# A change to a kernel

A Trainium2 kernel in raw Bass. Each change is traced through the code before it is run; then its result is given, and at the end why.

## The kernel

This version passes the check below. Parts that the changes do not touch are left out, as marked.

~~~python
from contextlib import ExitStack
import numpy as np
import concourse.bass as bass
from concourse import mybir
F32 = mybir.dt.float32
BF16 = mybir.dt.bfloat16
I32 = mybir.dt.int32
U16 = mybir.dt.uint16
ALU = mybir.AluOpType
ACT = mybir.ActivationFunctionType
AX = mybir.AxisListType
RMAX = bass.bass_isa.ReduceOp.max
ds = bass.ds
P = 128
NO_NODE = 1 << 20
GROUP = 4
# ... lines 17 to 22 stand in the diff
    t = -(-(ew + nb - 1) // P) * P
    return nb, nb * P, ew, t
def wait(eng, s, value):
    if not (isinstance(value, int) and value <= 0):
        eng.wait_ge(s, value)
def wait_apart(eng, s, value):
    if not (isinstance(value, int) and value <= 0):
        eng.wait_ge(s, value)
# ... lines 31 to 45 stand in the diff
    NB, NP, EW, T = sizes(n_nodes, n_edges)
    D = x.shape[1]
    H, C = att_src.shape
    MUL = w1_s.shape[0]
    NBAS = fc_w1.shape[0]
    HW = D + H
    WR = D + 4
    OR = D + 1
    NG, NU, NC = T // GROUP, T // PAIR, T // P
    NQ = -(-NC // 4)
    SLOPE, EPS = 0.2, 1e-5
    S8, S64 = float(1 / np.sqrt(float(NBAS))), float(1 / np.sqrt(float(MUL)))
    INV_SQRT3 = 0.5773502691896258
    assert NP <= 1 << 16 and D == 256 and H * C == D and MUL == C == 64 and NBAS == 8 and NB <= P and D == 4 * MUL
    def dram(name, shape, dt):
        return nc.dram_tensor(name, shape, dt).ap()
    h_tab = dram("h_tab", [NP, HW], F32)
# ... lines 63 to 69 stand in the diff
        def sb(name, shape, dt=F32):
            return ctx.enter_context(nc.sbuf_tensor(name, shape, dt))
        def sem(name):
            return ctx.enter_context(nc.semaphore(name))
        def sems(prefix, names):
            return [sem(f"{prefix}_{n}") for n in names.split()]
        PS = ctx.enter_context(nc.psum_tensor("PS", [P, 8, 512], F32))
        ident = sb("ident", [P, P])
# ... lines 78 to 84 stand in the diff
        rank_top = sb("rank_top", [P, 1])
        w2m = sb("w2m", [P, 5 * MUL])
        gfull = sb("gfull", [P, D])
        srcF = sb("srcF", [P, T])
        valid = sb("valid", [P, T], BF16)
# ... lines 90 to 96 left out
        big = sb("big", [P, BIG])
        ACC = BIG - NB * HW
        TABLES = 2 * EW + 2 * T + 4 * NC * P
        assert ACC * NB >= 0 and TABLES <= NB * HW and (3 * D // 2 - HW) * NB <= ACC
# ... lines 101 to 108 stand in the diff
            used[name] = at + n
            assert used[name] <= limit, (name, used[name], limit)
            return where[:, at:at + n]
        def cut(n, new_stage=False):
            return cut_of("arena", arena, ARENA, n, 0 if new_stage else None)
        def cut_b(n, new_stage=False):
            return cut_of("arena", arena, ARENA, n, B_KEPT if new_stage else None)
        def cut_a(n, new_stage=False):
            return cut_of("big", big, ACC, n, 0 if new_stage else None)
# ... lines 118 to 126 left out
        bounds = cut_a(2)
        cnt = cut_a(8)
        two = cut_a(33)
        b128 = cut_a(NC)
        tile_col = cut_a(NC)
# ... lines 132 to 138 stand in the diff
        B_KEPT = used["arena"]
        iota_n = cut(P)
        zeros = cut(ZERO * OR)[0:32, :]
        fc1 = cut(P)[0:2 * NBAS, :]
        fc2 = cut(P)
# ... lines 144 to 168 left out
        za = cut_a(2 * GROUP * H).rearrange("p (s k h) -> p s k h", s=2, k=GROUP)
        ad = cut_a(4 * GROUP * H).rearrange("p (s k h) -> p s k h", s=2, k=GROUP)
        zb = cut_a(2 * GROUP * H).rearrange("p (s k h) -> p s k h", s=2, k=GROUP)
        b_h = cut_b(TURN * D, True).rearrange("p (s d) -> p s d", s=TURN)
        b_x = cut_b(TURN * D).rearrange("p (s d) -> p s d", s=TURN)
# ... lines 174 to 180 stand in the diff
        mv = sb("mv", [P, TURN, 4])
        wt = cut(TURN * PAIR * WR, True).rearrange("p (s k d) -> p s k d", s=TURN, k=PAIR)
        c_ot = cut(2 * GROUP * P // 2).bitcast(BF16).rearrange("p (s k e) -> p s k e", s=2, k=GROUP)
        mid = cut(2 * PAIR * 6 * MUL).rearrange("p (s k c u) -> p s k c u", s=2, k=PAIR, c=6)
        midT = cut(PAIR * 3 * P).rearrange("p (k c e) -> p k c e", k=PAIR, c=3)
# ... lines 186 to 194 left out
        c_sh = sb("c_sh", [P, TURN, PAIR, 3])
        Y_BANK, T_BANK, V_BANK, SUM_BANK, S_BANK, COUNT_BANK = (0, 1), (2, 3), 4, 5, 6, 7
        o_s = PS[:, S_BANK, 0:PAIR * MUL].rearrange("p (k u) -> p k u", k=PAIR)
        o_v = PS[:, V_BANK, :].rearrange("p (k j u) -> p k j u", k=PAIR, j=4)
# ... lines 199 to 211 stand in the diff
        s_xin = sems("s_xin", "0 1")
        s_zero = sem("s_zero")
        s_hst = sems("s_hst", "0 1")
        s_hps, s_hev, s_sdin, s_sdf, s_sdst, s_sdp, s_sdT, s_amax, s_gmax, s_lg, s_self, s_acc0, s_dl = sems(
            "s", "hps hev sdin sdf sdst sdp sdT amax gmax lg self acc0 dl")
        (s_idx, s_oh, s_otp, s_ots, s_ad, s_z, s_p, s_msg, s_agg, s_acc, s_f1, s_t1, s_h1, s_f2, s_t2, s_h2, s_f3,
         s_wev) = sems("a", "idx oh otp ots ad z p msg agg acc f1 t1 h1 f2 t2 h2 f3 wev")
        slots = "0 1 2 3"
        s_hg, s_otst, s_ea, s_sh, s_wst = (sems(f"a_{n}", slots) for n in ("hg", "otst", "ea", "sh", "wst"))
        (s_rden, s_bt, s_bsum, s_bskip, s_bv, s_bm, s_be, s_belu, s_bs, s_bmv, s_brstd, s_bx1, s_bxp, s_bxT, s_by,
         s_bout, s_br, s_bmid, s_blo) = sems(
            "b", "rden t sum skip v m e elu s mv rstd x1 xp xT y out r mid lo")
        s_bin, s_bst = sems("b_in", slots), sems("b_st", slots)
        (s_cy, s_csh, s_csame, s_cix, s_cpr, s_cmid, s_ccnt, s_cnum, s_cmt, s_cmT, s_co, s_cos, s_cov, s_cturn, s_csum, s_ccmb) = sems(
# ... lines 226 to 234 stand in the diff
        LG_PARTS, LG_SELF = 10, 13
        HUGE, RANGE = 1e30, 60.0
        IN_RANGE = "both rows are clamped to their range where they are built"
# ... lines 238 to 241 left out
        x1b = x1_tab.rearrange("(b p) d -> b p d", p=P)
        def one(v, i):
            return v[ds(i, 1)].rearrange("o p d -> (o p) d")
        def when_wide(eng):
            eng.wait_ge(s_flag, 1)
# ... lines 247 to 252 left out
        def _(sp):
            loads = [0]
            def load(to, what, done=s_w):
                sp.dma_start(to, what).then_inc(done, 16)
                loads[0] += 1
# ... lines 258 to 266 left out
            def load_x(c, s, before):
                wait(sp, s_hps, before)
                sp.dma_start(x_in[:, s, :, :], xv[:, :, ds(c * (CHUNK * P), CHUNK * P)]).then_inc(s_xin[s], 16)
            for c in range(2):
# ... lines 271 to 281 stand in the diff
                load(w2m[half_no * MUL:(half_no + 1) * MUL, to * MUL:(to + 1) * MUL], w2_v[MUL:2 * MUL, :])
            for i in range(2):
                load(fc1[i * NBAS:(i + 1) * NBAS, i * MUL:(i + 1) * MUL], fc_w1)
                load(fc2[i * MUL:(i + 1) * MUL, i * MUL:(i + 1) * MUL], fc_w2)
# ... lines 286 to 299 left out
            def step_a(g, s, there):
                e = (s + 3) % TURN
                if there(g + 3):
                    wait(sp, s_f1, g)
                    sp.dma_start(eat[0:2 * NBAS, e, :], one(ea8, g + 3)).then_inc(s_ea[e], 16)
# ... lines 305 to 346 left out
            def step_c(u, s, there):
# ... lines 348 to 352 left out
                if there(u + 3):
# ... lines 354 to 356 left out
                    for k in range(PAIR):
                        sp.dma_start(wt[:, n, k, :], one(wv, w[k])).then_inc(s_cw[n], 16)
                if s % 2 == 0 and there(u):
                    wait(sp, s_csame, u)
                    sp.dma_start(c_src[:, :],
                                 src_tab[ds(u * PAIR, GROUP), :].rearrange("(o k) e -> o (k e)", o=1
                                                                          ).to_broadcast([P, GROUP * P])
                                 ).then_inc(s_cpa[s // 2], 16)
            steps(sp, NU, 4, 0, step_c)
# ... lines 366 to 381 stand in the diff
        def _(pool):
            g = nc.gpsimd
# ... lines 384 to 390 left out
            g.memset(half[:, :], -0.5).then_inc(s_iota, 1)
# ... lines 392 to 431 left out
            def step_b(b, s, there):
                n = (s + 2) % TURN
                if there(b + 2):
                    hs = b_h[:, n, :]
                    hs4 = hs.rearrange("p (h c) -> p h c", h=H)
                    wait_apart(pool, s_bin[n], landed(b + 2, n, 3))
                    g.tensor_tensor(hs4, hs4, pself[:, ds(b + 2, 1), :].rearrange("p o (h c) -> p (o h) c", c=1
                                                                                  ).to_broadcast([P, H, C]),
                                    ALU.mult).then_inc(s_bt, 1)
# ... lines 441 to 443 left out
                if there(b):
                    wait(pool, s_bmv, 3 * (b + 1))
                    g.tensor_tensor(mv[:, s, 3:4], mv[:, s, 2:3], half[:, 0:1], ALU.pow).then_inc(s_brstd, 1)
# ... lines 447 to 449 left out
            def step_c(u, s, there):
                if there(u):
                    wait_apart(pool, s_cix, 2 * (u + 1))
                    for k in range(PAIR):
                        q = s % 2 * PAIR + k
                        wait_apart(pool, s_ccmb, u + 1)
                        wait_apart(pool, s_add[q], 8 * u - 8 * (s % 2))
# ... lines 457 to 478 stand in the diff
            act.wait_ge(s_watt, 1)
            a.copy(Wx[:, :, D:], PS[:, 6, 0:4 * H].rearrange("p (k j) -> p k j", k=2)).then_inc(s_hwatt, 1)
            def evacuate_h(c, s, stored):
                wait_apart(act, s_hst[s], stored)
                for k in range(CHUNK):
                    wait_apart(act, s_hps, CHUNK * c + k + 1)
                    a.copy(h_out[:, s, k, :], PS[:, k, 0:HW]).then_inc(s_hev, 1)
# ... lines 486 to 492 left out
            for q in range(NQ):
                n = min(4, NC - 4 * q) * P
                act.wait_ge(s_sdp, q + 1)
                a.copy(srcF[:, q * 4 * P:q * 4 * P + n], PS[:, q % 2, 0:n]).then_inc(s_sdT, 1)
# ... lines 497 to 507 left out
            def step_a(g, s, there):
# ... lines 509 to 516 left out
                if there(g - 3):
                    wait(act, s_wst[o], landed(g - 7, o) if there(g - 7) else 0)
                    wait(act, s_sh[o], landed(g - 3, o))
# ... lines 520 to 528 left out
                if there(g - 1):
                    wait(act, s_f2, g)
                    wait(act, s_h2, g - 2)
                    a.activation(t2[:, m % 2, :], PS[:, 7, 0:2 * P], ACT.Tanh, scale=0.5).then_inc(s_t2, 1)
                if there(g + 1):
                    wait(act, s_f1, g + 2)
                    wait(act, s_h1, g)
                    a.activation(t1[:, n % 2, :], PS[:, 6, 0:2 * P], ACT.Tanh, scale=0.5).then_inc(s_t1, 1)
                if there(g + 1):
                    wait(act, s_otp, g + 2)
                    wait(act, s_otst[n], landed(g - 3, n) if there(g - 3) else 0)
                    wait(act, s_ad, g - 2)
# ... lines 541 to 547 stand in the diff
                    a.activation(b_e[:, n, :], b_v[:, n, :], ACT.Relu, scale=-1.0).then_inc(s_bm, 1)
                if there(b + 1):
# ... lines 550 to 559 stand in the diff
                    a.copy(b_x1T[:, m % 2, :, :], PS[:, 2, 0:256].rearrange("p (k n) -> p k n", k=2)).then_inc(s_bxT, 1)
                if there(b - 2):
                    wait(act, s_br, b - 1)
                    a.copy(y3[:, ds(b - 2, 1), 1, :].rearrange("p o d -> p (o d)"), b_r[:, s % 2, :]).then_inc(s_bmid, 1)
# ... lines 564 to 567 left out
            def step_c(u, s, there):
# ... lines 569 to 574 left out
                if there(u - 2):
# ... lines 576 to 578 left out
                    a.copy(o_sb[:, q, :, 0:MUL], o_s).then_inc(s_cos, 1)
# ... lines 580 to 582 left out
                if there(u):
                    wait(act, s_cw[s], landed(u, s, PAIR))
                    wait(act, s_cov, u - 3)
                    a.copy(c_sh[:, s, :, :], wt[:, s, :, D + 1:D + 4]).then_inc(s_csh, 1)
                if there(u - 3):
# ... lines 588 to 590 left out
                    a.copy(c_num[:, o, :, :], counts).then_inc(s_cnum, 1)
                    wait_apart(act, s_cnum, u - 2)
                    for k in range(PAIR):
                        wait(act, s_add[q + k], 8 * (u - 3) - 8 * (o % 2) - 16 if there(u - 7) else 0)
# ... lines 595 to 610 stand in the diff
            pe.wait_ge(s_const, 1)
            pe.wait_ge(s_tab, TAB_WINDOWS)
            mm(PS[0:NB, 7, 64:65], upper[0:NB, 0:NB], cnt[0:NB, 3:4], start=True, stop=True).then_inc(s_tabp, 1)
# ... lines 614 to 617 left out
            for c in range(-(-T // 512)):
                e = min(T, (c + 1) * 512)
                last = mm(PS[0:33, c, 0:e - c * 512], two[0:NB, :], stepm[:, c * 512:e], start=True, stop=True)
            last.then_inc(s_tabp, 1)
            pe.wait_ge(s_watt_in, 16 * N_W_ATT)
            for k in range(2):
                for m in range(2):
                    last = mm(PS[:, 6, k * 2 * H:(k + 1) * 2 * H], WTs[:, m, k * P:(k + 1) * P], att[:, m, :],
                              start=(m == 0), stop=(m == 1))
            last.then_inc(s_watt, 1)
            pe.wait_ge(s_hwatt, 1)
            pe.wait_ge(s_win, 1)
            def node_maps(c, s, arrived):
                pe.wait_ge(s_xin[s], arrived)
                for k in range(CHUNK):
                    wait(pe, s_hev, 2 * (CHUNK * (c - 1) + k + 1))
                    for j in range(2):
                        last = mm(PS[:, k, 0:D + 2 * H], x_in[:, s, j, k * P:(k + 1) * P], Wx[:, j, :],
# ... lines 636 to 644 left out
            for q in range(NQ):
# ... lines 646 to 648 left out
                for w, z in enumerate((sd_f[:, :, 0, :], sd_f[:, :, 1, :])):
                    for c in range(4 * q, min(4 * q + 4, NC)):
                        last = nc.tensor.transpose(PS[:, 2 * w + q % 2, c % 4 * P:(c % 4 + 1) * P], z[:, c, :],
# ... lines 652 to 655 left out
            with when_wide(pe):
                with pe.Fori(0, T) as t:
# ... lines 658 to 660 left out
                    for h in range(H):
                        last = nc.tensor.transpose(PS[:, 0, h * P:(h + 1) * P],
# ... lines 663 to 666 left out
            def step_a(g, s, there):
                n, m, p, o = (s + 1) % TURN, (s - 1) % TURN, (s - 2) % TURN, (s - 3) % TURN
                def third_layer():
                    wait(pe, s_h2, g - 2)
                    wait(pe, s_wev, 6 * (g - 3))
                    for k in range(2):
                        for i in range(2):
                            last = mm(PS[:, 4 + i, k * D:(k + 1) * D],
# ... lines 675 to 697 left out
                if there(g + 1):
                    wait(pe, s_ea[n], landed(g + 1, n))
                    wait(pe, s_h1, g + 1)
                    mm(PS[:, 6, 0:2 * P], fc1[:, :], eat[0:2 * NBAS, n, :], start=True, stop=True).then_inc(s_f1, 1)
                if there(g):
                    wait(pe, s_ots, g + 1)
                    wait(pe, s_z, 5 * (g - 1) + 1)
                    for k in range(GROUP):
                        last = mm(PS[:, 1, k * 6 * H:(k + 1) * 6 * H], ots[:, s, k, :],
                                  ac3[:, ds(b[k], 1), :, :].rearrange("p o i j -> p (o i j)"), start=True, stop=True)
                    last.then_inc(s_ad, 1)
                if there(g + 1):
                    wait(pe, s_oh, g + 2)
                    wait(pe, s_ots, g + 1)
                    for k in range(GROUP):
                        last = nc.tensor.transpose(otp[:, k, :], oh[:, n, k, :].bitcast(BF16)[:, 1::2], ident_b[:, :])
                    last.then_inc(s_otp, 1)
# ... lines 715 to 717 left out
            def step_b(b, s, there):
                m, n = (s - 1) % TURN, (s + 2) % TURN
                if there(b - 2):
                    wait(pe, s_bxT, b - 1)
# ... lines 722 to 729 stand in the diff
                    wait(pe, s_bv, b + 1)
                    mm(PS[:, n % 2, 0:D], b_xT[:, n, 0, :], skw[:, 0, :], start=True, stop=False)
                    mm(PS[:, n % 2, 0:D], b_xT[:, n, 1, :], skw[:, 1, :], start=False, stop=False)
                    mm(PS[:, n % 2, 0:D], ones[0:1, :], brow[:, :], start=False, stop=True).then_inc(s_bskip, 1)
                if there(b - 1):
                    wait(pe, s_bx1, 2 * b)
                    wait(pe, s_bxT, b - 1)
                    for j in range(2):
                        last = nc.tensor.transpose(PS[:, 2, j * P:(j + 1) * P], b_x1[:, m, j * P:(j + 1) * P], ident[:, :])
                    last.then_inc(s_bxp, 1)
            steps(pe, NB, 2, 2, step_b)
            pe.wait_ge(s_blo, NB)
            def step_c(u, s, there):
                n, m, o = (s + 1) % TURN, (s - 1) % TURN, (s - 3) % TURN
                def transpose_mid(k):
                    wait(pe, s_cmid, u)
                    wait(pe, s_cmT, PAIR * (u - 2) + k + 1)
                    for j in range(3):
                        last = nc.tensor.transpose(PS[:, T_BANK[k], j * P:(j + 1) * P],
                                                   mid[:, m % 2, k, 2 * j:2 * j + 2, :].rearrange("p c u -> p (c u)"),
                                                   ident[:, :])
                    last.then_inc(s_cmt, 1)
                def sum_equal():
# ... lines 753 to 756 left out
                    for k in range(PAIR):
                        last = mm(summed[:, k, :], same[:, o, k, :], o_sb[:, o % 2, k, :], start=True, stop=True)
                    last.then_inc(s_csum, 1)
                def count():
                    wait(pe, s_cnum, u - 3)
                    for k in range(PAIR):
                        eq = same[:, o, k, :].bitcast(BF16)[:, 1::2]
                        mm(counts[:, k, 0:1], eq, valid[:, ds((u - 3) * PAIR + k, 1)], start=True, stop=True)
                        last = mm(counts[:, k, 1:2], eq, rank_b[:, :], start=True, stop=True)
                    last.then_inc(s_ccnt, 1)
                def second_map():
                    wait(pe, s_cos, u - 1)
                    wait(pe, s_cov, u - 1)
                    for k in range(PAIR):
                        wait(pe, s_cmT, PAIR * (u - 1) + k + 1)
                        mm(o_s[:, k, :], midT[:, k, 0, :], w2m[:, 0:MUL], start=True, stop=True)
                        for j in range(2):
                            last = mm(o_v[:, k, 2 * j:2 * j + 2, :].rearrange("p j u -> p (j u)"), midT[:, k, 1 + j, :],
                                      w2m[:, (1 + 2 * j) * MUL:(3 + 2 * j) * MUL], start=True, stop=True)
                    last.then_inc(s_co, 1)
# ... lines 777 to 781 left out
                if there(u + 1):
                    if n % 2 == 0:
                        wait(pe, s_cin[n // 2], landed(u + 1, n))
                    wait(pe, s_cmid, u)
                    for k in range(PAIR):
                        for i in (2, 1, 0):
                            last = mm(PS[:, Y_BANK[n % 2], k * D:(k + 1) * D], c_ot[:, n // 2, n % 2 * PAIR + k, :],
                                      y3[:, ds(b[k], 1), i, :].rearrange("p o d -> p (o d)"),
                                      start=(i == 2), stop=(i == 0))
                    last.then_inc(s_cy, 1)
                if there(u - 3):
                    sum_equal()
                    count()
                if there(u - 1):
# ... lines 796 to 815 stand in the diff
            v.memset(fc1[:, :], 0.0).then_inc(s_zeroed, 1)
            dve.wait_ge(s_iota, 1)
            v.tensor_scalar(ident[:, :], iota_n[:, :], part_no[:, 0:1], None, ALU.is_equal)
# ... lines 819 to 845 left out
            v.tensor_scalar(b128[:, :], cols[:, :, 0], float(P), None, ALU.mult)
            link(v.tensor_tensor(tile_col[:, :], cols[:, :, 1], tile_col[:, :], ALU.add))
            v.tensor_scalar(wcol[:, :], tile_col[:, :], float(EW - 1), None, ALU.min).then_inc(s_win, 1)
# ... lines 849 to 855 stand in the diff
            v.tensor_scalar(w2m[MUL:P, 0:MUL], w2m[MUL:P, 0:MUL], INV_SQRT3, None, ALU.mult).then_inc(s_scaled, 1)
            dve.wait_ge(s_sdin, 16 * NC)
            v.tensor_copy(sd_f[:, :, 0, :], sd_in[:, :, 0, :])
            v.tensor_tensor(sd_f[:, :, 1, :], sd_in[:, :, 1, :],
                            b128[:, :].rearrange("p (c o) -> p c o", o=1).to_broadcast([P, NC, P]),
                            ALU.subtract).then_inc(s_sdf, 1)
# ... lines 862 to 993 left out
            def mean_and_variance(s, b, done):
                wait_apart(dve, done, 3 * b + 1)
                v.bn_aggr(mv[:, s, 0:2], stat[:, s, :]).then_inc(done, 1)
            def variance_plus_eps(s, b, done):
                wait(dve, done, 3 * b + 2)
                v.tensor_scalar(mv[:, s, 2:3], mv[:, s, 1:2], EPS, None, ALU.add).then_inc(done, 1)
            def normalized(to, of, s):
                return v.tensor_scalar(to, of, mv[:, s, 0:1], mv[:, s, 3:4], ALU.subtract, ALU.mult)
            def step_b(b, s, there):
# ... lines 1003 to 1013 left out
                if there(b + 1):
                    wait(dve, s_bsum, b + 2)
                    wait(dve, s_bskip, b + 2)
                    v.tensor_tensor(b_v[:, n, :], b_h[:, n, :], PS[:, n % 2, 0:D], ALU.add).then_inc(s_bv, 1)
# ... lines 1018 to 1021 left out
                if there(b - 1):
                    wait(dve, s_brstd, b)
                    wait(dve, s_bst[m], landed(b - 5, m) if there(b - 5) else 0)
                    normalized(b_x1[:, m, 0:MUL], b_v[:, m, 0:MUL], m).then_inc(s_bx1, 1)
                if there(b):
                    wait(dve, s_bs, b + 1)
                    v.bn_stats(stat[:, s, :], b_v[:, s, :]).then_inc(s_bmv, 1)
# ... lines 1029 to 1031 left out
                if there(b):
                    mean_and_variance(s, b, s_bmv)
                    variance_plus_eps(s, b, s_bmv)
                if there(b - 3):
                    wait(dve, s_bmid, b - 2)
# ... lines 1037 to 1046 stand in the diff
                m = s
                if there(u):
                    y = PS[:, Y_BANK[s % 2], :].rearrange("p (k d u) -> p k d u", k=PAIR, d=4)
# ... lines 1050 to 1052 left out
                    wait(dve, s_cw[s], landed(u, s, PAIR))
# ... lines 1054 to 1056 left out
                    v.tensor_tensor(evs[:, :, :, :], y[:, :, 1:4, :], sh1, ALU.mult).then_inc(s_cpr, 1)
                    v.tensor_tensor(mid[:, s % 2, :, 0:3:2, :], w[:, :, :, 0, :],
                                    y[:, :, 0:1, :].to_broadcast([P, PAIR, 2, MUL]), ALU.mult).then_inc(s_cpr, 1)
# ... lines 1060 to 1064 left out
                if there(u):
                    wait(dve, s_cpr, 4 * u + 1)
                    v.tensor_tensor(evt[:, :, :], evs[:, :, 0, :], evs[:, :, 1, :], ALU.add).then_inc(s_cpr, 1)
# ... lines 1068 to 1078 left out
                if there(u - 2):
                    wait(dve, s_cturn, u - 1)
                    v.tensor_tensor(o_sb[:, s % 2, :, MUL:D].rearrange("p k (d u) -> p k d u", d=3), turned[:, :, :, :],
                                    o_v[:, :, 1:4, :], ALU.add).then_inc(s_cov, 1)
# ... lines 1083 to 1093 left out
                if p % 2 == 0 and there(u - 2):
                    wait(dve, s_cpa[p // 2], landed(u - 2, p))
                    wait(dve, s_csum, u - 4)
                    wait(dve, s_ccnt, u - 4)
                    v.tensor_tensor(same[:, p:p + 2, :, :].rearrange("p s k e -> p (s k) e"),
                                    c_src.rearrange("p (k e) -> p k e", k=GROUP),
                                    srcF[:, ds((u - 2) * PAIR, GROUP)].rearrange("p (k o) -> p k o", o=1
# ... lines 1101 to 1144 stand in the diff
    from concourse.bass_utils import run_bass_kernel_spmd
    a = {k: np.asarray(v) for k, v in inputs.items()}
# ... lines 1147 to 1150 left out
    xp = np.zeros((np_, x.shape[1]), x.dtype)
# ... lines 1152 to 1180 left out
~~~

## The check

Each version is built for the chip and then run in the instruction-level simulator with its race detector on. The run must end, and the outputs must be finite and agree with the reference within bounds. A version can fail by a data race, a semaphore race, a deadlock, NaN or inf, wrong values, a read of memory that it has not written, or a refusal by the build. The simulator fills memory that was never written with NaN and refuses most reads of bytes that still belong to an earlier tile.

## Change 1, to the kernel above

~~~diff
--- before.py
+++ after.py
@@ -17,6 +17,7 @@
 PAIR = 2
 CHUNK = 7
 TURN = 4
+TURN_D = 8
 def sizes(n_nodes, n_edges):
     nb = -(-n_nodes // (P * 2 * CHUNK)) * 2 * CHUNK
     ew = -(-n_edges // P)
@@ -31,15 +32,15 @@
         eng.nop(nofuse=True)
 def landed(g, slot, dmas=1):
     return dmas * (16 // TURN * g + 16 - 16 // TURN * slot)
-def steps(eng, n, lead, tail, step):
-    first, last = 2 * TURN, (n - lead) // TURN * TURN
+def steps(eng, n, lead, tail, step, turn=TURN):
+    first, last = 2 * turn, (n - lead) // turn * turn
     for g in range(-lead, first):
-        step(g, g % TURN, lambda v: 0 <= v < n)
-    with eng.Fori(first // TURN, last // TURN) as i:
-        for slot in range(TURN):
-            step(i * TURN + slot, slot, lambda v: True)
+        step(g, g % turn, lambda v: 0 <= v < n)
+    with eng.Fori(first // turn, last // turn) as i:
+        for slot in range(turn):
+            step(i * turn + slot, slot, lambda v: True)
     for g in range(last, n + tail):
-        step(g, g % TURN, lambda v: 0 <= v < n)
+        step(g, g % turn, lambda v: 0 <= v < n)
 def kernel_body(nc, x, xT, edges_sd, window_ends, ea8, ea4, W, WT, att_src, att_dst, bias, skip_W,
                                 w1_s, w1_v, wsc_s, wsc_v, w2_s, w2_v, fc_w1, fc_w2, fc_w3, g_s, g_v, out,
                                 n_nodes, n_edges):
@@ -63,7 +64,7 @@
     w_tab = dram("w_tab", [T * P, WR], F32)
     ot_tab = dram("ot_tab", [NG, P, GROUP * P], BF16)
     src_tab = dram("src_tab", [T, P], U16)
-    x1_tab = dram("x1_tab", [NP, 2 * D], F32)
+    x1_tab = dram("x1_tab", [NP, D], F32)
     ZERO = -(-(NP + P) // (NG * 32))
     part = [dram(f"part{k}", [NG * 32 * ZERO, OR], F32) for k in range(GROUP)]
     with ExitStack() as ctx:
@@ -78,7 +79,7 @@
         ident_b = sb("ident_b", [P, P], BF16)
         part_no = sb("part_no", [P, 1])
         trash = sb("trash", [P, 1])
-        half = sb("half", [P, 2])
+        half = sb("half", [P, 4])
         rank_i = sb("rank_i", [P, 1], I32)
         rank = rank_i[:, :].bitcast(F32)
         rank_b = sb("rank_b", [P, 1], BF16)
@@ -101,8 +102,9 @@
         acc = big[:, ACC:].rearrange("p (b d) -> p b d", d=HW)
         y3 = big[:, :].bitcast(BF16).rearrange("p (b i d) -> p b i d", i=3, d=D)
         tables = big[:, ACC:]
-        ARENA = 10400
+        ARENA = 10152
         arena = sb("arena", [P, ARENA])
+        wsc = sb("wsc", [P, 2, P])
         used = {}
         def cut_of(name, where, limit, n, at=None):
             at = used.get(name, 0) if at is None else at
@@ -132,7 +134,7 @@
         wcol = cut_a(NC).bitcast(I32)
         skw = cut(2 * D, True).rearrange("p (k n) -> p k n", k=2)
         brow = cut(D)[0:1, :]
-        wm = cut(4 * P).rearrange("p (k m u) -> p k m u", k=2, m=2)
+        wm = cut(2 * P).rearrange("p (k u) -> p k u", k=2)
         ones = cut(P)
         pself = cut(NB * H).rearrange("p (b h) -> p b h", h=H)
         rden = cut(NB * H).rearrange("p (b h) -> p b h", h=H)
@@ -174,7 +176,7 @@
         b_xT = cut_b(TURN * 2 * P).rearrange("p (s k n) -> p s k n", s=TURN, k=2)
         b_v = cut_b(TURN * D).rearrange("p (s d) -> p s d", s=TURN)
         b_e = cut_b(TURN * D).rearrange("p (s d) -> p s d", s=TURN)
-        b_x1 = cut_b(TURN * 2 * D).rearrange("p (s d) -> p s d", s=TURN)
+        b_x1 = cut_b(TURN * D).rearrange("p (s d) -> p s d", s=TURN)
         b_x1T = cut_b(2 * 2 * P).rearrange("p (s k n) -> p s k n", s=2, k=2)
         b_r = cut_b(2 * D).rearrange("p (s d) -> p s d", s=2)
         stat = sb("stat", [P, TURN, 6])
@@ -199,13 +201,20 @@
         summed = PS[:, SUM_BANK, :].rearrange("p (k d) -> p k d", k=PAIR)
         counts = PS[:, COUNT_BANK, 0:PAIR * 2].rearrange("p (k c) -> p k c", k=PAIR)
         c_num = sb("c_num", [P, TURN, PAIR, 2])
-        d_p = cut(TURN * GROUP * OR, True).rearrange("p (s k d) -> p s k d", s=TURN, k=GROUP)
-        d_x = cut(TURN * 2 * D).rearrange("p (s d) -> p s d", s=TURN)
+        d_p = cut_a(TURN * GROUP * OR, True).rearrange("p (s k d) -> p s k d", s=TURN, k=GROUP)
+        d_x = cut(TURN_D * D, True).rearrange("p (s d) -> p s d", s=TURN_D)
+        d_xT = cut(2 * 2 * P).rearrange("p (s k n) -> p s k n", s=2, k=2)
+        d_sc = cut(2 * D).rearrange("p (s d) -> p s d", s=2)
         d_o = cut(TURN * D).rearrange("p (s d) -> p s d", s=TURN)
-        d_q = cut(TURN * D).rearrange("p (s d) -> p s d", s=TURN)
+        d_q = cut(D)
         d_z = cut(TURN * D).rearrange("p (s d) -> p s d", s=TURN)
         d_out = cut(TURN * D).rearrange("p (s d) -> p s d", s=TURN)
-        d_n = sb("d_n", [P, TURN, 8])
+        d_sq = sb("d_sq", [P, TURN, 2])
+        d_pk = sb("d_pk", [P, TURN, 4])
+        d_pw = sb("d_pw", [P, TURN, 4])
+        d_nm = sb("d_nm", [P, TURN, 1])
+        DEG, MS, VAR = slice(0, 1), slice(1, 3), slice(3, 4)
+        TAB_BANK, D_T_BANK, SC_BANK = (0, 1, 2, 3), 4, (5, 6)
         (s_iota, s_zeroed, s_const, s_watt_in, s_w, s_scaled, s_ends, s_tab, s_tabp, s_win, s_watt, s_hwatt) = sems(
             "s", "iota zeroed const watt_in w scaled ends tab tabp win watt hwatt")
         s_flag, s_mcol, s_mrow, s_mps, s_mc, s_mdone = sems("m", "flag col row ps c done")
@@ -226,9 +235,9 @@
             "c", "y sh same ix pr mid cnt num mt mT o os ov turn sum cmb")
         s_cw, s_add = sems("c_w", slots), sems("c_add", slots)
         s_cin, s_cpa = sems("c_in", "0 1"), sems("c_pa", "0 1")
-        (s_dsum, s_ddeg, s_ddn, s_do, s_dsq, s_dms, s_drs, s_dn, s_dz, s_dmv, s_drstd, s_dout) = sems(
-            "d", "sum deg dn o sq ms rs n z mv rstd out")
-        s_din, s_dx, s_dst = sems("d_in", slots), sems("d_x", slots), sems("d_st", slots)
+        (s_dsum, s_dxp, s_dxT, s_dmap, s_dsc, s_dpk, s_dpw, s_do, s_dsq, s_dn, s_dz, s_dmv, s_dnm, s_dout) = sems(
+            "d", "sum xp xT map sc pk pw o sq n z mv nm out")
+        s_din, s_dst = sems("d_in", slots), sems("d_st", slots)
         block = ctx.enter_context(nc.Block())
         TAB_WINDOWS, TAB_STEPS = 5, 8
         SD_PARTS = 2
@@ -271,11 +280,11 @@
                 load_x(c, c, 0)
             load(skw[:, :, :], skip_W.rearrange("(k p) n -> p k n", p=P))
             load(brow[:, :], bias.rearrange("(o n) -> o n", o=1))
-            for m, s_part, v_part in ((0, w1_s, w1_v), (1, wsc_s, wsc_v)):
-                load(wm[0:MUL, 0, m, 0:MUL], s_part)
-                load(wm[MUL:P, 0, m, MUL:P], v_part)
-                load(wm[0:MUL, 1, m, 0:MUL], v_part)
-                load(wm[MUL:P, 1, m, MUL:P], v_part)
+            for to, s_part, v_part in ((wm, w1_s, w1_v), (wsc, wsc_s, wsc_v)):
+                load(to[0:MUL, 0, 0:MUL], s_part)
+                load(to[MUL:P, 0, MUL:P], v_part)
+                load(to[0:MUL, 1, 0:MUL], v_part)
+                load(to[MUL:P, 1, MUL:P], v_part)
             load(w2m[:, 0:MUL], w2_s)
             load(w2m[0:MUL, MUL:2 * MUL], w2_v[0:MUL, :])
             for half_no, to in ((1, 2), (0, 3), (1, 4)):
@@ -366,16 +375,19 @@
             for k in range(GROUP):
                 sp.wait_ge(s_add[k], 16 * NG)
             pb = [q[0:NP, :].rearrange("(b p) d -> b p d", p=P) for q in part]
-            def step_d(b, s, there):
+            ob = out.rearrange("(b p) d -> b p d", p=P)
+            def step_d(b, slot, there):
+                s = slot % TURN
+                n, o = (slot + 4) % TURN_D, (s - 6) % TURN
                 if there(b + 4):
-                    wait(sp, s_dsum, b + 1)
+                    wait(sp, s_do, b + 1)
+                    sp.dma_start(d_x[:, n, :], one(x1b, b + 4)).then_inc(s_din[s], 16)
                     for k in range(GROUP):
                         sp.dma_start(d_p[:, s, k, :], one(pb[k], b + 4)).then_inc(s_din[s], 16)
-                n = (s + 2) % TURN
-                if there(b + 2):
-                    wait(sp, s_dz, b - 1)
-                    sp.dma_start(d_x[:, n, :], one(x1b, b + 2)).then_inc(s_dx[n], 16)
-            steps(sp, NB, 4, 0, step_d)
+                if there(b - 6):
+                    wait(sp, s_dout, b - 5)
+                    sp.dma_start(one(ob, b - 6), d_out[:, o, :]).then_inc(s_dst[o], 16)
+            steps(sp, NB, 4, 6, step_d, TURN_D)
             for s in range(TURN):
                 sp.wait_ge(s_dst[s], 16 * len(range(s, NB, TURN)))
         @block.gpsimd
@@ -457,22 +469,12 @@
                         pool.indirect_dma_start(part[q], bass.IndirectOffsetOnAxis(ap=c_idx[:, s, k:k + 1], axis=0),
                                                 o_cmb[:, s, k, :], None, compute_op=ALU.add).then_inc(s_add[q], 16)
             steps(pool, NU, 0, 0, step_c)
-            ob = out.rearrange("(b p) d -> b p d", p=P)
-            def step_d(b, s, there):
-                m, n, o = (s - 1) % TURN, (s + 2) % TURN, (s - 3) % TURN
-                if there(b - 3):
-                    wait_apart(pool, s_dout, 2 * (b - 2))
-                    pool.dma_start(one(ob, b - 3), d_out[:, o, :]).then_inc(s_dst[o], 16)
-                if there(b):
-                    wait(pool, s_dms, b + 1)
-                    g.tensor_tensor(d_n[:, s, 4:6], d_n[:, s, 2:4], half[:, 0:2], ALU.pow).then_inc(s_drs, 1)
-                if there(b + 2):
-                    wait(pool, s_ddeg, b + 3)
-                    g.tensor_tensor(d_n[:, n, 1:2], d_n[:, n, 0:1], half[:, 0:1], ALU.pow).then_inc(s_ddn, 1)
-                if there(b - 1):
-                    wait(pool, s_dmv, 3 * b)
-                    g.tensor_tensor(mv[:, m, 3:4], mv[:, m, 2:3], half[:, 0:1], ALU.pow).then_inc(s_drstd, 1)
-            steps(pool, NB, 2, 3, step_d)
+            def step_d(b, slot, there):
+                s = slot % TURN
+                wait_apart(pool, s_dout, b - 7)
+                wait(pool, s_dpk, b + 3)
+                g.tensor_tensor(d_pw[:, s, :], d_pk[:, s, :], half[:, :], ALU.pow).then_inc(s_dpw, 1)
+            steps(pool, NB, 2, 5, step_d, TURN_D)
         @block.scalar
         def _(act):
             a = nc.scalar
@@ -541,7 +543,7 @@
                     a.copy(ots[:, n, :, :], otp).then_inc(s_ots, 1)
             steps(act, NG, 3, 3, step_a)
             def step_b(b, s, there):
-                m, o, n = (s - 1) % TURN, (s - 2) % TURN, (s + 1) % TURN
+                m, n = (s - 1) % TURN, (s + 1) % TURN
                 if there(b + 1):
                     wait(act, s_bv, b + 2)
                     wait(act, s_bs, b - 2)
@@ -550,10 +552,9 @@
                     wait(act, s_bm, b + 2)
                     a.activation(b_e[:, n, :], b_e[:, n, :], ACT.Exp, scale=-1.0).then_inc(s_be, 1)
                 if there(b - 2):
-                    maps = PS[:, 3 + s % 2, :].rearrange("p (j m u) -> p j m u", j=2, m=2)
                     wait(act, s_by, b - 1)
-                    a.copy(y3[:, ds(b - 2, 1), 0, :].rearrange("p o (j u) -> p (o j) u", j=2), maps[:, :, 0, :])
-                    a.copy(b_x1[:, o, D:].rearrange("p (j u) -> p j u", j=2), maps[:, :, 1, :]).then_inc(s_bout, 1)
+                    a.copy(y3[:, ds(b - 2, 1), 0, :].rearrange("p o d -> p (o d)"), PS[:, 3 + s % 2, 0:D]
+                           ).then_inc(s_bout, 1)
                 if there(b - 1):
                     wait(act, s_bxp, b)
                     wait(act, s_by, b - 2)
@@ -595,16 +596,33 @@
                     a.copy(o_cmb[:, o, :, 0:D], summed)
                     a.copy(o_cmb[:, o, :, D], c_num[:, o, :, 0]).then_inc(s_ccmb, 1)
             steps(act, NU, 0, 3, step_c)
-            def step_d(b, s, there):
-                n = (s + 1) % TURN
+            def step_d(b, slot, there):
+                s = slot % TURN
+                o = (s - 5) % TURN
+                if there(b):
+                    wait(act, s_do, b + 1)
+                    a.activation(d_q[:, 0:MUL], d_o[:, s, 0:MUL], ACT.Square, scale=float(1 / np.sqrt(MUL)),
+                                 accum_out=d_sq[:, s, 0:1])
+                    a.activation(d_q[:, MUL:D], d_o[:, s, MUL:D], ACT.Square, scale=float(1 / np.sqrt(3 * MUL)),
+                                 accum_out=d_sq[:, s, 1:2]).then_inc(s_dsq, 1)
                 if there(b + 1):
-                    wait(act, s_do, b + 2)
-                    wait(act, s_dms, b - 2)
-                    a.activation(d_q[:, n, 0:MUL], d_o[:, n, 0:MUL], ACT.Square, scale=float(1 / np.sqrt(MUL)),
-                                 accum_out=d_n[:, n, 6:7])
-                    a.activation(d_q[:, n, MUL:D], d_o[:, n, MUL:D], ACT.Square, scale=float(1 / np.sqrt(3 * MUL)),
-                                 accum_out=d_n[:, n, 7:8]).then_inc(s_dsq, 1)
-            steps(act, NB, 1, 0, step_d)
+                    wait(act, s_dmap, b + 2)
+                    wait(act, s_do, b)
+                    a.copy(d_sc[:, (s + 1) % 2, :], PS[:, SC_BANK[(s + 1) % 2], 0:D]).then_inc(s_dsc, 1)
+                if there(b + 2):
+                    wait(act, s_dxp, b + 3)
+                    wait(act, s_dmap, b + 1)
+                    a.copy(d_xT[:, s % 2, :, :], PS[:, D_T_BANK, 0:2 * P].rearrange("p (k n) -> p k n", k=2)
+                           ).then_inc(s_dxT, 1)
+                if there(b - 5):
+                    wait(act, s_dnm, b - 4)
+                    wait(act, s_dst[o], landed(b - 9, o) if there(b - 9) else 0)
+                    scale, bias_col = d_pw[:, (s - 1) % TURN, VAR], d_nm[:, o, :]
+                    a.activation(d_out[:, o, 0:MUL], d_z[:, o, 0:MUL], ACT.Identity, bias=bias_col, scale=scale)
+                    a.activation(d_out[:, o, MUL:D].rearrange("p (u d) -> p d u", d=3),
+                                 d_z[:, o, MUL:D].rearrange("p (d u) -> p d u", d=3), ACT.Identity, bias=bias_col,
+                                 scale=scale).then_inc(s_dout, 1)
+            steps(act, NB, 2, 5, step_d, TURN_D)
         @block.tensor
         def _(pe):
             mm = nc.tensor.matmul
@@ -722,8 +740,8 @@
                     wait(pe, s_bout, b - 3)
                     wait(pe, s_br, b - 3)
                     for j in range(2):
-                        last = mm(PS[:, 3 + n % 2, j * D:(j + 1) * D], b_x1T[:, n % 2, j, :],
-                                  wm[:, j, :, :].rearrange("p m u -> p (m u)"), start=True, stop=True)
+                        last = mm(PS[:, 3 + n % 2, j * P:(j + 1) * P], b_x1T[:, n % 2, j, :], wm[:, j, :],
+                                  start=True, stop=True)
                     last.then_inc(s_by, 1)
                 if there(b + 2):
                     wait(pe, s_bin[n], landed(b + 2, n, 3))
@@ -796,20 +814,38 @@
                     second_map()
             steps(pe, NU, 1, 3, step_c)
             pe.wait_ge(s_ccmb, NU)
-            def step_d(b, s, there):
-                n = (s + 3) % TURN
+            def step_d(b, slot, there):
+                s = slot % TURN
+                n, x = (s + 3) % TURN, (slot + 2) % TURN_D
+                if there(b + 2):
+                    wait(pe, s_din[(s + 2) % TURN], landed(b + 2, (s + 2) % TURN, 1 + GROUP))
+                    wait(pe, s_dxT, b + 2)
+                    for j in range(2):
+                        last = nc.tensor.transpose(PS[:, D_T_BANK, j * P:(j + 1) * P], d_x[:, x, j * P:(j + 1) * P],
+                                                   ident[:, :])
+                    last.then_inc(s_dxp, 1)
                 if there(b + 3):
-                    wait(pe, s_din[n], landed(b + 3, n, GROUP))
+                    wait(pe, s_din[n], landed(b + 3, n, 1 + GROUP))
                     wait(pe, s_do, b)
                     for k in range(GROUP):
-                        last = mm(PS[:, n, 0:OR], ident[:, :], d_p[:, n, k, :], start=(k == 0), stop=(k == GROUP - 1))
+                        last = mm(PS[:, TAB_BANK[n], 0:OR], ident[:, :], d_p[:, n, k, :], start=(k == 0),
+                                  stop=(k == GROUP - 1))
                     last.then_inc(s_dsum, 1)
-            steps(pe, NB, 3, 0, step_d)
+                if there(b + 2):
+                    wait(pe, s_dxT, b + 3)
+                    wait(pe, s_dsc, b + 1)
+                    for j in range(2):
+                        last = mm(PS[:, SC_BANK[s % 2], j * P:(j + 1) * P], d_xT[:, s % 2, j, :], wsc[:, j, :],
+                                  start=True, stop=True)
+                    last.then_inc(s_dmap, 1)
+            steps(pe, NB, 3, 0, step_d, TURN_D)
         @block.vector
         def _(dve):
             v = nc.vector
             v.memset(att[:, :, :], 0.0)
-            v.memset(wm[:, :, :, :], 0.0)
+            v.memset(wm[:, :, :], 0.0)
+            v.memset(wsc[:, :, :], 0.0)
+            v.memset(d_pk[:, :, :], 1.0)
             for tile in (zeros, fc2, two, w2m):
                 v.memset(tile[:, :], 0.0)
             v.memset(ones[:, :], 1.0)
@@ -849,7 +885,8 @@
             dve.wait_ge(s_win, 1)
             v.memset(tables[:, 0:2 * EW + 2 * T], 0.0).then_inc(s_acc0, 1)
             dve.wait_ge(s_w, 16 * N_W)
-            v.tensor_scalar(wm[:, :, :, :], wm[:, :, :, :], S64, None, ALU.mult)
+            v.tensor_scalar(wm[:, :, :], wm[:, :, :], S64, None, ALU.mult)
+            v.tensor_scalar(wsc[:, :, :], wsc[:, :, :], S64, None, ALU.mult)
             v.tensor_scalar(fc3[:, :], fc3[:, :], S64 / 2, None, ALU.mult)
             v.tensor_scalar(fc2[:, :], fc2[:, :], S64 / 2, None, ALU.mult)
             v.tensor_scalar(fc1[:, :], fc1[:, :], S8, None, ALU.mult)
@@ -1037,10 +1074,9 @@
                     v.tensor_tensor(y3[:, ds(b - 3, 1), 2, :].rearrange("p o d -> p (o d)"), b_r[:, (s + 1) % 2, :],
                                     y3[:, ds(b - 3, 1), 1, :].rearrange("p o d -> p (o d)"), ALU.subtract).then_inc(s_blo, 1)
                 if there(b - 2):
-                    maps = PS[:, 3 + s % 2, :].rearrange("p (j m u) -> p j m u", j=2, m=2)
                     wait(dve, s_bout, b - 1)
-                    v.tensor_tensor(b_r[:, s % 2, :].rearrange("p (j u) -> p j u", j=2), maps[:, :, 0, :],
-                                    y3[:, ds(b - 2, 1), 0, :].rearrange("p o (j u) -> p (o j) u", j=2), ALU.subtract
+                    v.tensor_tensor(b_r[:, s % 2, :], PS[:, 3 + s % 2, 0:D],
+                                    y3[:, ds(b - 2, 1), 0, :].rearrange("p o d -> p (o d)"), ALU.subtract
                                     ).then_inc(s_br, 1)
             steps(dve, NB, 1, 3, step_b)
             def step_c(u, s, there):
@@ -1101,44 +1137,49 @@
                                                                                          ).to_broadcast([P, GROUP, P]),
                                     ALU.is_equal).then_inc(s_csame, 2)
             steps(dve, NU, 0, 4, step_c)
-            def step_d(b, s, there):
-                n2, n, m = (s + 2) % TURN, (s + 1) % TURN, (s - 1) % TURN
-                if there(b - 1):
-                    wait(dve, s_drs, b)
-                    v.scalar_tensor_tensor(d_z[:, m, 0:MUL], d_o[:, m, 0:MUL], d_n[:, m, 4:5], gfull[:, 0:MUL],
-                                           ALU.mult, ALU.mult).then_inc(s_dn, 1)
-                    v.scalar_tensor_tensor(d_z[:, m, MUL:D], d_o[:, m, MUL:D], d_n[:, m, 5:6], gfull[:, MUL:D],
-                                           ALU.mult, ALU.mult).then_inc(s_dn, 1)
-                if there(b + 1):
-                    wait(dve, s_ddn, b + 2)
-                    wait(dve, s_dx[n], landed(b + 1, n))
-                    v.scalar_tensor_tensor(d_o[:, n, :], PS[:, n, 0:D], d_n[:, n, 1:2], d_x[:, n, D:], ALU.mult,
-                                           ALU.add).then_inc(s_do, 1)
-                if there(b):
-                    wait(dve, s_dsq, b + 1)
-                    v.tensor_scalar(d_n[:, s, 2:4], d_n[:, s, 6:8], EPS, None, ALU.add).then_inc(s_dms, 1)
-                if there(b - 1):
-                    wait(dve, s_dn, 2 * b)
-                    v.tensor_tensor(d_z[:, m, :], d_z[:, m, :], d_x[:, m, 0:D], ALU.add).then_inc(s_dz, 1)
+            def step_d(b, slot, there):
+                s = slot % TURN
+                n2, n1, m1, m2, m3 = ((s + i) % TURN for i in (2, 1, -1, -2, -3))
+                wait(dve, s_dpw, b - 1)
                 if there(b + 2):
                     wait(dve, s_dsum, b + 3)
-                    v.tensor_scalar(d_n[:, n2, 0:1], PS[:, n2, D:D + 1], 1.0, float(2 * MUL), ALU.max, ALU.mult
-                                    ).then_inc(s_ddeg, 1)
+                    v.tensor_scalar(d_pk[:, s, DEG], PS[:, TAB_BANK[n2], D:D + 1], 1.0, float(2 * MUL), ALU.max,
+                                    ALU.mult)
+                if there(b - 1):
+                    wait(dve, s_dsq, b)
+                    v.tensor_scalar(d_pk[:, s, MS], d_sq[:, m1, :], EPS, None, ALU.add)
+                if there(b - 4):
+                    wait(dve, s_dmv, 2 * (b - 4) + 2)
+                    v.tensor_scalar(d_pk[:, s, VAR], mv[:, s, 1:2], EPS, None, ALU.add).then_inc(s_dpk, 1)
+                else:
+                    v.memset(d_pk[:, s, VAR], 1.0).then_inc(s_dpk, 1)
+                if there(b - 3):
+                    wait(dve, s_dn, 2 * (b - 2))
+                    v.tensor_tensor(d_z[:, m3, :], d_z[:, m3, :], d_x[:, (slot - 3) % TURN_D, :], ALU.add).then_inc(s_dz, 1)
+                if there(b + 1):
+                    wait(dve, s_dpw, b + 2)
+                    wait(dve, s_dsc, b + 2)
+                    wait(dve, s_dsq, b - 2)
+                    v.scalar_tensor_tensor(d_o[:, n1, :], PS[:, TAB_BANK[n1], 0:D], d_pw[:, m1, DEG],
+                                           d_sc[:, (s + 1) % 2, :], ALU.mult, ALU.add).then_inc(s_do, 1)
+                if there(b - 3):
+                    wait(dve, s_dz, b - 2)
+                    v.bn_stats(stat[:, m3, :], d_z[:, m3, :]).then_inc(s_dmv, 1)
                 if there(b - 2):
-                    wait(dve, s_drstd, b - 1)
-                    wait(dve, s_dst[n2], landed(b - 6, n2) if there(b - 6) else 0)
-                    normalized(d_out[:, n2, 0:MUL], d_z[:, n2, 0:MUL], n2).then_inc(s_dout, 1)
-                if there(b - 1):
-                    wait(dve, s_dz, b)
-                    v.bn_stats(stat[:, m, :], d_z[:, m, :]).then_inc(s_dmv, 1)
-                if there(b - 2):
-                    normalized(d_out[:, n2, MUL:D].rearrange("p (u d) -> p d u", d=3),
-                               d_z[:, n2, MUL:D].rearrange("p (d u) -> p d u", d=3), n2).then_inc(s_dout, 1)
-                if there(b - 1):
-                    mean_and_variance(m, b - 1, s_dmv)
-                if there(b - 1):
-                    variance_plus_eps(m, b - 1, s_dmv)
-            steps(dve, NB, 2, 2, step_d)
+                    wait(dve, s_dpw, b + 2)
+                    wait(dve, s_dout, b - 5)
+                    v.scalar_tensor_tensor(d_z[:, m2, 0:MUL], d_o[:, m2, 0:MUL], d_pw[:, m1, 1:2], gfull[:, 0:MUL],
+                                           ALU.mult, ALU.mult).then_inc(s_dn, 1)
+                    v.scalar_tensor_tensor(d_z[:, m2, MUL:D], d_o[:, m2, MUL:D], d_pw[:, m1, 2:3], gfull[:, MUL:D],
+                                           ALU.mult, ALU.mult).then_inc(s_dn, 1)
+                if there(b - 5):
+                    wait(dve, s_dpw, b + 2)
+                    v.scalar_tensor_tensor(d_nm[:, m1, :], mv[:, m1, 0:1], -1.0, d_pw[:, m1, VAR], ALU.mult, ALU.mult
+                                           ).then_inc(s_dnm, 1)
+                if there(b - 3):
+                    wait_apart(dve, s_dmv, 2 * (b - 3) + 1)
+                    v.bn_aggr(mv[:, m3, 0:2], stat[:, m3, :]).then_inc(s_dmv, 1)
+            steps(dve, NB, 2, 5, step_d, TURN_D)
 _WEIGHTS = ["bias", "skip_W", "w1_s", "w1_v", "wsc_s", "wsc_v", "w2_s", "w2_v", "fc_w1", "fc_w2", "fc_w3", "g_s", "g_v"]
 def kernel(**inputs):
     import concourse.bacc as bacc
~~~

### Trace

1. Hunks in order.
   - `TURN_D = 8`; `steps` gains `turn`.
   - `x1_tab` goes from 2*D to D columns; `half` goes to [P, 4].
   - `ARENA` 10400 to 10152; new `wsc` [P, 2, P]; `wm` loses its m axis; `b_x1` is D wide.
   - `d_p` moves into `big`. `d_x` gets 8 slots. `d_xT`, `d_sc`, `d_sq`, `d_pk`, `d_pw`, `d_nm` are new, and `d_q` has one slot. Banks are 0-3, 4 and (5, 6).
   - The stage D semaphores are renamed.
   - SP: weight loads, stage D loads and now the stores. Pool: one `pow` of four columns per step.
   - ACT: one `y3` copy in stage B; squares, evacuations and the final affine in stage D.
   - PE: narrower stage B maps; transposes, sums and the `wsc` map in stage D.
   - DVE: memsets, scaling, the stage B residual and a reordered stage D.

2. `steps`, turn 8. `first` is 16 and `last` is (NB-lead)//8*8. NB is a multiple of 14. For NB = 28 and lead 4, `last` is 24: prologue -4..15, loop 16..23, tail from 24. The greatest b+lead inside the loop is at most NB-1. Only NB = 14 would give `last` = 8 < 16. NB is not printed. `d_p` needs 4*4*257 = 4112 words below `ACC`, and the printed lower bound of `ACC` is 124*NB, which already covers 4112 from NB = 42. A `big` large enough to make an arena of about 40 KB worth trimming points to a large NB. This stays a small risk.

3. Space. Stage D cuts 2048+512+512+1024+256+1024+1024 = 6400 words, below 10152. Outside the arena: `wsc` +1024 B, arena -992, `half` +8, `d_sq` +32, `d_pk` +64, `d_pw` +64, `d_nm` +16, `d_n` -128. That is +88 B. `wm` frees 256 words in the kept part, more than the 248 taken off, so stages A and B still fit. Stage C's total has omitted cuts and cannot be formed.

4. Weights. The `wsc` memset stands before `fc1`'s memset, which increments `s_zeroed`. The loads are still eight. Scaling follows the `s_w` wait and precedes the `s_scaled` increment. `wsc[:, j, :]` is [128, 128] and gives columns j*P, the same order as the old m = 1 half.

5. Stage B. PE writes `PS[:, 3 + n % 2, 0:256]`; ACT copies 0:D and increments `s_bout` once; DVE subtracts the same range. `b_x1` and `x1_tab` are both D wide. Could the omitted store line mismatch? It uses the whole slot in a form not printed, and both sides shrank together. ACT's `o` disappears from `step_b`; none of the printed lines of that function uses it now.

6. Overlays entering D. SP waits `s_add[k] >= 16*NG` for all k before loading `d_x` (over `wt`) and `d_p` (over `y3`). Every add follows the matmuls on `y3`. PE enters after `s_ccmb >= NU`, so banks 4-6 are drained. All arena writes by ACT and DVE descend from `s_din`.

7. Load counts. SP at b = -4 has slot 4, so n = 0 and s = 0: block 0, five DMAs, 80. PE waits `landed(0, 0, 5)` = 80. Block 4 gives 160. Could a later load meet PE's second wait on the same value? Block b+4 is issued after `s_do >= b+1`, and do(b) needs map(b), which PE issues after that second wait. Closed.

8. `d_x` reuse. Block b+4 overwrites block b-4, whose last read is the `d_z` add in DVE step b-1. do(b) is issued later in that same step, and VectorE is a strict FIFO by the Trainium skill's PSUM page, so `s_do = b+1` covers it. The transpose of b-4 precedes do(b-4) through `s_dxT`, `s_dmap` and `s_dsc`.

9. PSUM.
   - Bank 4: transpose of b+2 waits `s_dxT >= b+2`, meaning b+1 was copied out.
   - Banks 5/6: map of b+2 waits `s_dsc >= b+1`, meaning block b was copied out.
   - Banks 0-3: sum of b+3 waits `s_do >= b`, block b-1 in the same bank.
   - `d_xT` has `s_dmap >= b+1`; `d_sc` has `s_do >= b`.

10. Packed powers. pw(j) holds degree j+2, mean squares j-1, variance j-4. DVE step b reads slot b-1: block b+1 for `s_do`, b-2 for `s_dn`, b-5 for `s_dnm`. ACT step b reads slot b-1 for block b-5. All match. DVE rewriting `d_pk[s]` waits `s_dpw >= b-1`, which is pw(b-4). Pool rewriting `d_pw[s]` waits `s_dout >= b-7`, the output of b-8, which read pw(b-4); DVE's reads of pw(b-4) in step b-3 precede dpk(b). Unwritten columns? `v.memset(d_pk[:, :, :], 1.0)` fills them, and every value raised to -0.5 is positive.

11. Statistics. `s_dmv` is 2(b-3)+1 after `bn_stats` and +2 after `bn_aggr`; the variance column in step b waits 2(b-4)+2. `mv[:, s]` is block b-4, `mv[:, m1]` is b-5. In the tail step b = NB+4 the mean of NB-1 was already waited for at NB+3.

12. `d_sq`: ACT square(b) overwrites b-4, read by DVE in step b-3; `s_do >= b+1` comes from step b-1. `d_q` has one slot and no reader, so its only hazard is ACT writing over ACT. Would the detector object? ScalarE is a strict FIFO and nothing consumes those bytes; the Trainium skill warns about same-engine reads of fresh writes. The residual doubt concerns the checker only.

13. `d_o`: do(b+1) waits `s_dsq >= b-2` (block b-3), and DVE's own `s_dn` read of b-3 is in step b-1. `d_z`: `s_dn` for b-2 waits `s_dout >= b-5`, block b-6. `d_nm` for b-5 overwrites b-9; at NB+4 that is NB-5, whose output was waited for at NB+1. `d_out` waits `landed(b-9, o)`, four blocks back.

14. Deadlock, middle step b = 20. DVE do(21) needs sc(21), ACT step 20. ACT step 20 first needs do(20), DVE step 19, and map(21), PE step 19. That needs xT(21), ACT step 19, after square(19). PE step 19 also needs din(22), SP step 18, which needs do(18). ACT step 19 ends with out(14), needing nm(14), DVE step 19. Pool step 19 needs dpk(19) and out(11). Nothing reaches DVE step 20. Start: sum(0) in PE step -3, xp(0), xT(0), map(0), then sc(0) in ACT step -1 and do(0) in DVE step -1. Does xT(0) precede map(0)? ACT step -2 waits only xp(0), which PE issues first.

15. Tail. Pool and DVE both run -2..NB+4, NB+7 increments each; nm(NB-1) waits `s_dpw >= NB+6`, reached. SP tail 6 stores block NB-1, and the final `s_dst` counts match one store per block.

16. Arithmetic and legality. Identity with scale rstd and bias -mean*rstd equals the old subtract and multiply. The Trainium skill's ScalarE page allows [128, 1] pointer scale and bias. Pool touches no PSUM. Each DVE instruction has at most one PSUM tensor. The residual adds `d_x` before the statistics, as before.

17. Weighing. No fault follows from the printed lines. The riskiest new access is Pool's overwrite of `d_pw[:, s, :]` while ACT may still read its variance column, closed by `wait_apart(pool, s_dout, b - 7)`. What remains is the unseen NB, stage C's arena total, 88 B of growth and the single `d_q`. The forecast is a pass.

Verdict before the run: it passes the check (chance of passing: 82 in 100).

### Result

The version passed the check. It also gave the right result on a Trainium2 chip.

## Why change 1 passed

A near version failed with a data race:

~~~text
RaceCondition: Single-core race (core 0)
WRITE(d_pw) without proper synchronization with prior op READ(d_pw) which is Activation instruction #12090, but this WRITE is only synchronized with Activation instructions through #12088.
Prior Instruction I-4272 : ACT Activation out=[dt.float32@arena_set+5952:[[10152, 128], [1, 3], [3, 64]]] in=[dt.float32@arena_set+4928:[[10152, 128], [1, 192]], dt.float32@d_nm_set+2:[[4, 128], [1, 1]], dt.float32@d_pw_set+11:[[16, 128], [1, 1]], 0] func=ActivationFunctionType.Identity  update:S[d_out]++1
[cut]
~~~

From that version to this one:

~~~diff
--- before.py
+++ after.py
@@ -472,6 +472,6 @@
             def step_d(b, slot, there):
                 s = slot % TURN
+                wait_apart(pool, s_dout, b - 7)
                 wait(pool, s_dpk, b + 3)
-                wait(pool, s_dpw, b - 2)
                 g.tensor_tensor(d_pw[:, s, :], d_pk[:, s, :], half[:, :], ALU.pow).then_inc(s_dpw, 1)
             steps(pool, NB, 2, 5, step_d, TURN_D)
~~~

The weakest place is the last reuse of `d_pw`. ACT's output of block c reads the variance column of pw(c+4), and Pool step c+8 overwrites that slot. `wait_apart(pool, s_dout, b - 7)` demands exactly output b-8 first.

The near version had `wait(pool, s_dpw, b - 2)` instead, which only counts Pool's own increments. Most steps were still ordered, through DVE: `wait(dve, s_dout, b - 5)` in step b-1 covers output b-7 before `s_dpk` lets Pool step b go. That wait sits under `if there(b - 2)`, so its last run is at b = NB+1 and covers only output NB-5. Pool step NB+4 needs output NB-4.

The message fits: `d_pw_set+11` is slot 2, column 3 (`VAR`), `d_nm_set+2` is slot 2, and the ACT read is the second `ACT.Identity` instruction. In the tail ACT issues only the two Identity instructions per step, so "only synchronized with Activation instructions through #12088" likely marks the end of output NB-5, and #12090 the end of NB-4. The message does not name the Pool step. The rule, that a rewrite must be ordered after every other engine's read, comes from the message. The simulator run and the chip run both accept the final version.

The trace in hindsight. The forecast was right. Steps 10 and 17 decided it: Pool step b overwrites pw(b-4), and the wait on `s_dout` covers output b-8. The trace did not say that this line is needed only at Pool step NB+4, since DVE's own `s_dout` wait orders the earlier steps. Step 2 guessed that NB is large, step 3 left stage C's arena total open, step 5 rested on an unprinted store line, and step 12 left the single `d_q` open. The pass settles these for the tested shapes. The near message's offsets `+4928` and `+5952` agree with the cuts counted in step 3.

To carry over. When a pipeline packs values for several blocks into one rotating slot, take the last tail steps separately: a wait under `there(...)` on another engine may have protected the reuse in the loop and be absent there.
